# A change to a kernel

A Trainium2 kernel in raw Bass. Each change is traced through the code before it is run; then its result is given, and at the end why.

## The inputs

From the reference program:

~~~python
kernel_name = 'mk_decoder_preln_d1_seqx_r8_860fb2'
~~~

The reference program's inputs, by name, type and shape:

~~~text
x: float32 [32, 64, 256]
ctx_2048: float32 [32, 64, 256]
mask_BxS2_bk0: bool [32, 64]
L0_attn_Wqkv: float32 [768, 256]
L0_attn_bqkv: float32 [768]
L0_attn_Wout: float32 [256, 256]
L0_attn_bout: float32 [256]
L0_xattn_norm_w: float32 [256]
L0_xattn_wq: float32 [256, 256]
L0_xattn_wk: float32 [256, 256]
L0_xattn_wv: float32 [256, 256]
L0_xattn_wo: float32 [256, 256]
L0_xattn_wg: float32 [256, 256]
L0_ffn_gate_W: float32 [6, 256]
L0_ffn_W1: float32 [6, 256, 176]
L0_ffn_b1: float32 [6, 176]
L0_ffn_W2: float32 [6, 176, 256]
L0_ffn_b2: float32 [6, 256]
~~~

## The kernel

This version passes the check below. Parts that the changes do not touch are left out, as marked.

~~~python
from contextlib import ExitStack
import numpy as np
import concourse.bass as bass
from concourse import mybir
ALU = mybir.AluOpType
ACT = mybir.ActivationFunctionType
AX = mybir.AxisListType
F32 = mybir.dt.float32
U32 = mybir.dt.uint32
U8 = mybir.dt.uint8
B, S, H = 32, 64, 256
NH, HD = 16, 16
E, F, TOPK = 6, 176, 2
P = 128
KC = H // P
BT = P // S
T = B // BT
HP = NH // 2
HQ = P // (2 * HD)
FH = F // 2
VW = HD + 1
SELF, CROSS = 0, 1
HIDDEN = -1e30
FLOOR = -1e29
LN_EPS, RMS_EPS = 1e-5, 1e-6
C_IDENT = 0
C_CAUSAL = C_IDENT + P
C_HEADS = C_CAUSAL + S
C_IOTA = C_HEADS + 2 * S
C_TILE = C_IOTA + E
C_SPREAD = C_TILE + T
C_END = C_SPREAD + P
def shape_constants():
    c = np.zeros((P, C_END), np.float32)
    p = np.arange(P)
    c[:, C_IDENT:C_IDENT + P] = np.eye(P)
    c[:, C_CAUSAL:C_CAUSAL + S] = np.where(np.arange(S)[None] > (p % S)[:, None], HIDDEN, 0.0)
    for odd in range(2):
        c[:, C_HEADS + odd * S:C_HEADS + (odd + 1) * S] = ((p // HD % 2 == odd) * HD ** -0.5)[:, None]
    c[:, C_IOTA:C_IOTA + E] = np.arange(E)
    c[:B, C_TILE:C_TILE + T] = (p[:B, None] // BT == np.arange(T)[None])
    c[:B, C_SPREAD:C_SPREAD + P] = (p[:B, None] % BT == (p // S)[None])
    return c
def decoder_layer(nc, x, ctxT, hidden, consts, wqkvT, bqk_cols, bv_cols, woutT, bout, nw_cols, wqT, wkT, wvT, woT, wgT,
                  gateT, w1, b1, w2, b2, out):
    ctx = ExitStack()
    with ctx:
        def sb(name, shape, dt=F32):
            return ctx.enter_context(nc.sbuf_tensor(name, shape, dt))
        def sem(name):
            return ctx.enter_context(nc.semaphore(name))
        bank = [ctx.enter_context(nc.psum_tensor(f"bank{i}", [P, 512], F32)) for i in range(8)]
        X = sb("X", [P, T, H])
# ... lines 54 to 58 left out
        minus_half = sb("minus_half", [P, 1])
# ... lines 60 to 86 left out
        mx = [sb(f"mx{c}", [P, BT * HQ]) for c in range(KC)]
# ... lines 88 to 100 left out
        zt = [sb(f"zt{i}", [P, KC, P]) for i in range(2)]
        w1c = [sb(f"w1c{i}", [P, BT, TOPK, KC * F]) for i in range(2)]
        w2c = [sb(f"w2c{i}", [FH + 1, BT, TOPK, 2 * H]) for i in range(2)]
        logit = sb("logit", [B, 8])
        top = sb("top", [B, 8])
        ntop = sb("ntop", [B, 1])
        ex = sb("ex", [B, E])
        exs = sb("exs", [B, 2])
        prob = sb("prob", [B, 8])
        p8 = sb("p8", [B, 8])
        i8 = sb("i8", [B, 8], U32)
        i8f = sb("i8f", [B, TOPK])
        cs = sb("cs", [B, 2])
# ... lines 114 to 119 left out
        b1s = sb("b1s", [FH, B, TOPK, 2])
        hs = sb("hs", [P, TOPK * 2, FH])
        hb = [sb(f"hb{k}", [FH, 2, P]) for k in range(TOPK)]
        hT = [sb(f"hT{k}", [FH + 1, 2, P]) for k in range(TOPK)]
        part = sb("part", [P, H])
        res = [sb(f"res{i}", [P, H]) for i in range(2)]
        x_in0, x_in1, c_in, qkv_in, w_in, cross_in, ffn_in = (
            sem(n) for n in ("x_in0", "x_in1", "c_in", "qkv_in", "w_in", "cross_in", "ffn_in"))
        ctx_in = [sem(f"ctx_in{i}") for i in range(2)]
        setup_pool, setup_dve, bias_mm, bias_b, bias_ready = (
            sem(n) for n in ("setup_pool", "setup_dve", "bias_mm", "bias_b", "bias_ready"))
        six0_ready, mv0_ready, factor0 = sem("six0_ready"), sem("mv0_ready"), sem("factor0")
        six1_ready, mv1_ready = sem("six1_ready"), sem("mv1_ready")
        factor1 = [sem(f"factor1_{l}") for l in range(2)]
        mf_ready = [None] + [sem(f"mf_ready{l}") for l in (1, 2)]
        xn_ready, xb_ready = sem("xn_ready"), sem("xb_ready")
        x_done, xT_ready = sem("x_done"), sem("xT_ready")
        q_done, k_done, v_done, g_done = (sem(n) for n in ("q_done", "k_done", "v_done", "g_done"))
        q_ready, v_ready, th_ready = (
            sem(n) for n in ("q_ready", "v_ready", "th_ready"))
# ... lines 140 to 143 left out
        mx_kept = [sem(f"mx_kept{c}") for c in range(KC)]
        less = [sem(f"less{c}") for c in range(KC)]
        pr_ready = [sem(f"pr_ready{c}") for c in range(KC)]
        t_done = [sem(f"t_done{c}") for c in range(KC)]
        pT_ready = [sem(f"pT_ready{c}") for c in range(KC)]
        pv_done, sum_kept, sum_inv, on_ready = (sem(n) for n in ("pv_done", "sum_kept", "sum_inv", "on_ready"))
        o_done, oT_ready, wo_done, gate_done, x_ready = (
            sem(n) for n in ("o_done", "oT_ready", "wo_done", "gate_done", "x_ready"))
        z_ready, zt_done, zT_ready, zs_ready = (sem(n) for n in ("z_ready", "zt_done", "zT_ready", "zs_ready"))
        gate_dve, gate_pe, gate_act, irow_in = (sem(n) for n in ("gate_dve", "gate_pe", "gate_act", "irow_in"))
        w1_act, w1_pool, w2_dve = (sem(n) for n in ("w1_act", "w1_pool", "w2_dve"))
        w2_in = [sem(f"w2_in{i}") for i in range(2)]
        ht_done = [sem(f"ht_done{k}") for k in range(TOPK)]
        hb_ready = [sem(f"hb_ready{k}") for k in range(TOPK)]
        hT_ready = [sem(f"hT_ready{k}") for k in range(TOPK)]
        zt_kept, h_done, hs_ready, y_done, part_ready, res_ready = (
            sem(n) for n in ("zt_kept", "h_done", "hs_ready", "y_done", "part_ready", "res_ready"))
        stored = [sem(f"stored{i}") for i in range(2)]
        N_C, N_W, N_CROSS, N_FFN = 2, 6, 4, 6
        def reached(eng, s, n):
            if not isinstance(n, int) or n > 0:
                eng.wait_ge(s, n)
        def alone(eng, s):
            eng.wait_ge(s, 1)
        def held(eng, n):
            return n if isinstance(n, int) else eng.snap(eng.to_reg(n))
        def tile_of(buf, t):
            return buf[:, bass.ds(t, 1), :].rearrange("p a h -> p (a h)")
        def attention_steps(eng, step):
            step(-1, 1, SELF, None, None, None)
            step(0, 0, SELF, SELF, None, None)
            step(1, 1, SELF, SELF, SELF, None)
            step(2, 0, SELF, SELF, SELF, SELF)
            with eng.Fori(3, T - 2, 2) as j:
                step(j, 1, SELF, SELF, SELF, SELF)
                step(j + 1, 0, SELF, SELF, SELF, SELF)
            step(T - 1, 1, CROSS, SELF, SELF, SELF)
            step(T, 0, CROSS, CROSS, SELF, SELF)
            step(T + 1, 1, CROSS, CROSS, CROSS, SELF)
            step(T + 2, 0, CROSS, CROSS, CROSS, CROSS)
            step(T + 3, 1, CROSS, CROSS, CROSS, CROSS)
            step(T + 4, 0, CROSS, CROSS, CROSS, CROSS)
            with eng.Fori(T + 5, 2 * T - 2, 2) as j:
                step(j, 1, CROSS, CROSS, CROSS, CROSS)
                step(j + 1, 0, CROSS, CROSS, CROSS, CROSS)
            step(2 * T - 1, 1, None, CROSS, CROSS, CROSS)
            step(2 * T, 0, None, None, CROSS, CROSS)
            step(2 * T + 1, 1, None, None, None, CROSS)
            step(2 * T + 2, 0, None, None, None, None)
            step(2 * T + 3, 1, None, None, None, None)
        def z_tile(j, lc, behind):
            if not isinstance(j, int):
                return j - behind - T if lc == CROSS else None
            return j - behind - T if 0 <= j - behind - T < T else None
        def expert_steps(eng, step):
            step(-1, 1, True, False, False, False)
            step(0, 0, True, True, False, False)
            step(1, 1, True, True, True, False)
            step(2, 0, True, True, True, True)
            step(3, 1, True, True, True, True)
            with eng.Fori(4, T - 3, 2) as j:
                step(j, 0, True, True, True, True)
                step(j + 1, 1, True, True, True, True)
            step(T - 2, 0, True, True, True, True)
            step(T - 1, 1, False, True, True, True)
            step(T, 0, False, False, True, True)
            step(T + 1, 1, False, False, False, True)
        def expert_of(eng, t, b, k):
            return eng.value_load(irow[0:1, bass.ds(t * (BT * TOPK) + (b * TOPK + k), 1)], min_val=0, max_val=E - 1)
        def w1_of(e):
            return w1_sb[:, bass.ds(e, 1), :, :].rearrange("p e c f -> p (e c f)")
        def w2_of(e):
            return w2_sb[:, bass.ds(e, 1), :, :].rearrange("p e a h -> p (e a h)")
        block = ctx.enter_context(nc.Block())
        @block.sync
        def _(sp):
            xt = x.rearrange("(t p) h -> p t h", p=P)
            sp.dma_start(X[:, 0:2, :], xt[:, 0:2, :]).then_inc(x_in0, 16)
            sp.dma_start(wqkv_sb[:], wqkvT.rearrange("(c p) o -> p c o", p=P)).then_inc(qkv_in, 16)
            sp.dma_start(X[:, 2:T, :], xt[:, 2:T, :]).then_inc(x_in1, 16)
            sp.dma_start(wo_sb[SELF][:], woutT).then_inc(w_in, 16)
            sp.dma_start(wx["q"][:], wqT.rearrange("(c p) o -> p c o", p=P)).then_inc(w_in, 16)
            sp.dma_start(wx["g"][:], wgT.rearrange("(c p) o -> p c o", p=P)).then_inc(w_in, 16)
            def step(j, i, ln, la, lb, lc):
                if la == CROSS:
                    if not isinstance(j, int) or j > T + 1:
                        sp.wait_ge(v_done, j - 1)
                    sp.dma_start(cT[i][:], ctxT.rearrange("(c p) n -> p c n", p=P)[:, :, bass.ds((j - T) * P, P)]
                                 ).then_inc(ctx_in[i], 16)
                if isinstance(j, int) and j == T:
                    sp.dma_start(w1_sb[:], w1.rearrange("e (c p) f -> p e c f", p=P)).then_inc(ffn_in, 16)
                    sp.dma_start(w2_sb[0:FH, :, :, :], w2.rearrange("e (a p) h -> p e a h", p=FH)).then_inc(ffn_in, 16)
                    for a in range(2):
                        sp.dma_start(w2_sb[FH:FH + 1, :, a, :], b2.rearrange("(q e) h -> q e h", q=1)).then_inc(ffn_in, 16)
                    sp.dma_start(b1_sb[:], b1).then_inc(ffn_in, 16)
                    sp.dma_start(gw_sb[:], gateT.rearrange("(c p) e -> p c e", p=P)).then_inc(ffn_in, 16)
            attention_steps(sp, step)
            sp.wait_ge(gate_dve, 7)
            sp.dma_start(irow[:], i8[:, 0:TOPK]).then_inc(irow_in, 16)
            sp.wait_ge(irow_in, 16)
            sp.wait_ge(ffn_in, 16 * N_FFN)
            def expert_step(j, i, ahead, load, up, down):
                if load:
                    reached(sp, y_done, j - 1)
                    for k in range(TOPK):
                        sp.dma_start(w2c[i][:, 1, k, :], w2_of(expert_of(sp, j, 1, k))).then_inc(w2_in[i], 16)
                if down:
                    sp.wait_ge(res_ready, j - 1)
                    sp.dma_start(out[bass.ds((j - 2) * P, P), :], res[i][:]).then_inc(stored[i], 16)
            expert_steps(sp, expert_step)
            for i in range(2):
                sp.wait_ge(stored[i], 16 * (T // 2))
        @block.gpsimd
        def _(pool):
            pool.memset(minus_half[:], -0.5).then_inc(setup_pool, 1)
            pool.memset(ln_eps[:], LN_EPS).then_inc(setup_pool, 1)
            pool.memset(rms_eps[:], RMS_EPS).then_inc(setup_pool, 1)
            pool.memset(kd[:], 0.0).then_inc(setup_pool, 1)
            for i in range(2):
                pool.memset(vd[i][:], 0.0).then_inc(setup_pool, 1)
            pool.wait_ge(setup_pool, 6)
            for i in range(2):
                for b in range(BT):
                    pool.memset(vd[i][b * S:(b + 1) * S, :, b, HD:VW], 1.0).then_inc(setup_pool, 1)
            pool.wait_ge(setup_pool, 10)
            def step(j, i, ln, la, lb, lc):
                def entering_factor():
                    n = j + 1
                    pool.wait_ge(mv0_ready, n + 1)
                    pool.tensor_tensor(mv0[:, 3:4], mv0[:, 1:2], ln_eps[:], ALU.add).then_inc(factor0, 1)
                    pool.wait_ge(factor0, 2 * n + 1)
                    pool.tensor_tensor(mv0[:, 2:3], mv0[:, 3:4], minus_half[:], ALU.pow).then_inc(factor0, 1)
                def less_max(c):
                    t = j - 1
                    maxima = held(pool, t + 1)
                    if lb == CROSS:
                        alone(pool, setup_pool)
                    pool.wait_ge(mx_ready[c], maxima)
                    if lb == CROSS:
                        pool.tensor_scalar(mx[c][:], mx[c][:], FLOOR, None, ALU.max).then_inc(mx_kept[c], 1)
                        pool.wait_ge(mx_kept[c], t - T + 1)
                    s3 = sm[c][:].rearrange("p h b k -> p (h b) k")
                    pool.tensor_tensor(s3, s3, mx[c][:].unsqueeze(2).to_broadcast([P, BT * HQ, S]), ALU.subtract
                                       ).then_inc(less[c], 1)
                if lb is not None:
                    for c in range(KC):
                        less_max(c)
                if ln == SELF:
                    entering_factor()
                if lb == SELF:
                    t = j - 1
                    alone(pool, setup_pool)
                    if isinstance(j, int) and j == 1:
                        pool.wait_ge(bias_ready, 1)
                    pool.wait_ge(xn_ready, t + 1)
                    pool.tensor_tensor(tile_of(X, t), tile_of(X, t), bias_rows[:], ALU.add).then_inc(xb_ready, 1)
                if lc is not None:
                    t = j - 2
                    u = t - lc * T
                    chain, a, r, f = factor1[lc], mv1[:, 3:4], mv1[:, 1:2], mv1[:, 2:3]
                    per = 7 if lc == SELF else 2
                    pool.wait_ge(mv1_ready, t + 1)
                    pool.tensor_tensor(a, r, ln_eps[:], ALU.add).then_inc(chain, 1)
                    pool.wait_ge(chain, per * u + 1)
                    pool.tensor_tensor(f, a, minus_half[:], ALU.pow).then_inc(chain, 1)
                    if lc == SELF:
                        pool.wait_ge(chain, per * u + 2)
                        pool.tensor_tensor(a, r, f, ALU.mult).then_inc(chain, 1)
                        pool.wait_ge(chain, per * u + 3)
                        pool.tensor_tensor(a, a, f, ALU.mult).then_inc(chain, 1)
                        pool.wait_ge(chain, per * u + 4)
                        pool.tensor_tensor(a, a, rms_eps[:], ALU.add).then_inc(chain, 1)
                        pool.wait_ge(chain, per * u + 5)
                        pool.tensor_tensor(a, a, minus_half[:], ALU.pow).then_inc(chain, 1)
                        pool.wait_ge(chain, per * u + 6)
                        pool.tensor_tensor(f, f, a, ALU.mult).then_inc(chain, 1)
                    alone(pool, setup_pool)
                    pool.wait_ge(chain, per * u + per)
                    pool.tensor_copy(tile_of(mf[lc + 1], u), mv1[:, 0:3:2]).then_inc(mf_ready[lc + 1], 1)
            attention_steps(pool, step)
            def expert_step(j, i, ahead, load, up, down):
                if ahead:
                    n = j + 1
                    alone(pool, setup_pool)
                    reached(pool, h_done, j)
                    if isinstance(j, int) and j == -1:
                        pool.wait_ge(zT_ready, T)
                    pool.tensor_copy(zt[1 - i][:], zT[:, :, bass.ds(n * P, P)]).then_inc(zt_kept, 1)
                    if isinstance(j, int) and j == -1:
                        pool.wait_ge(irow_in, 16)
                        pool.wait_ge(ffn_in, 16 * N_FFN)
                    for k in range(TOPK):
                        ins = pool.tensor_copy(w1c[1 - i][:, 1, k, :], w1_of(expert_of(pool, n, 1, k)))
                    ins.then_inc(w1_pool, 1)
            expert_steps(pool, expert_step)
        @block.scalar
        def _(act):
            act.dma_start(const[:], consts).then_inc(c_in, 16)
            act.dma_start(bqk[:], bqk_cols).then_inc(c_in, 16)
            act.dma_start(bv[:], bv_cols).then_inc(w_in, 16)
            act.dma_start(nw[:], nw_cols).then_inc(w_in, 16)
            act.dma_start(bout_row[:], bout.rearrange("(a h) -> a h", a=1)).then_inc(w_in, 16)
            act.dma_start(hid8[:], hidden.rearrange("(a n) -> a n", a=1).to_broadcast([P, B * S])).then_inc(cross_in, 16)
            act.dma_start(wx["k"][:], wkT.rearrange("(c p) o -> p c o", p=P)).then_inc(cross_in, 16)
            act.dma_start(wx["v"][:], wvT.rearrange("(c p) o -> p c o", p=P)).then_inc(cross_in, 16)
            act.dma_start(wo_sb[CROSS][:], woT).then_inc(cross_in, 16)
            def step(j, i, ln, la, lb, lc):
                if isinstance(j, int) and j == 0:
                    act.wait_ge(c_in, 16 * N_C)
                    act.wait_ge(setup_pool, 10)
                if isinstance(j, int) and j == 2:
                    act.wait_ge(bias_mm, 1)
                    act.copy(bias_rows[:], bank[3][:, 0:H]).then_inc(bias_ready, 1)
                if lc is not None:
                    t = j - 2
                    for c in range(KC):
# ... lines 360 to 362 left out
                def keys(layer, t, c):
# ... lines 364 to 367 left out
                    for r in range(HQ):
                        rows = slice(r * 2 * HD, (r + 1) * 2 * HD)
                        k = bank[7][rows, c * P:(c + 1) * P]
                        if layer == SELF:
                            ins = act.activation(kd[rows, c, r, :], k, ACT.Identity, bias=bqk[rows, KC + c:KC + c + 1])
                        else:
                            ins = act.copy(kd[rows, c, r, :], k)
                    ins.then_inc(kd_ready[c], 1)
                if lb is not None:
                    keys(lb, j - 1, 1)
                if la is not None:
                    act.wait_ge(x_done, j + 1)
                    reached(act, v_done, j)
                    if la == CROSS:
                        reached(act, g_done, j - T)
                    if z_tile(j, lc, 4) is not None:
# ... lines 384 to 386 left out
                if tz is not None:
                    alone(act, setup_dve)
                    act.wait_ge(zt_done, tz + 1)
                    act.copy(zT[:, :, bass.ds(tz * P, P)], bank[2][:, H:2 * H].rearrange("p (c t) -> p c t", c=KC)
                             ).then_inc(zT_ready, 1)
                def softmax(c):
                    t = j - 1
                    act.wait_ge(less[c], t + 1)
                    reached(act, t_done[c], t)
                    act.activation(pr[c][:].rearrange("p h b k -> p (h b k)"), sm[c][:].rearrange("p h b k -> p (h b k)"),
                                   ACT.Exp).then_inc(pr_ready[c], 1)
                if lb is not None:
                    softmax(0)
                if lc is not None:
# ... lines 401 to 403 left out
                    act.copy(oT[:].rearrange("p h b q -> p b h q"), bank[2][:, 0:H].rearrange("p (b h q) -> p b h q", b=BT, h=2)
                             ).then_inc(oT_ready, 1)
                if la is not None:
                    keys(la, j, 0)
                if lb is not None:
                    softmax(1)
                if la is not None:
                    reached(act, pv_done, j - 1)
                    for b in range(BT):
                        rows = slice(b * S, (b + 1) * S)
                        ins = act.copy(vd[i][rows, :, b, 0:HD], bank[7][rows, H:2 * H].rearrange("p (h d) -> p h d", d=HD))
                    ins.then_inc(v_ready, 1)
                if la == CROSS:
                    act.wait_ge(g_done, j - T + 1)
                    reached(act, gate_done, j - T - 1)
                    act.activation(th[i][:], bank[6][:, H:2 * H], ACT.Tanh, scale=0.5).then_inc(th_ready, 1)
            attention_steps(act, step)
            act.wait_ge(gate_dve, 3)
            act.activation(ex[:], logit[:, 0:E], ACT.Exp, bias=ntop[:, 0:1], accum_out=exs[:, 0:1]).then_inc(gate_act, 1)
            act.wait_ge(irow_in, 16)
            act.wait_ge(ffn_in, 16 * N_FFN)
            def expert_step(j, i, ahead, load, up, down):
                if up:
                    t = j - 1
                    for k in range(TOPK):
                        act.wait_ge(hb_ready[k], t + 1)
                        reached(act, y_done, t)
                        act.activation(hT[k][0:FH, :, :].rearrange("p a t -> p (a t)"), hb[k][:].rearrange("p a t -> p (a t)"),
                                       ACT.Gelu).then_inc(hT_ready[k], 1)
                if load:
                    act.wait_ge(h_done, j + 1)
                    for k in range(TOPK):
                        reached(act, ht_done[k], j)
                    act.copy(hs[:].rearrange("p n f -> p (n f)"), bank[i][:, 0:TOPK * F]).then_inc(hs_ready, 1)
                if ahead:
                    alone(act, setup_dve)
                    reached(act, h_done, j)
                    for k in range(TOPK):
                        ins = act.copy(w1c[1 - i][:, 0, k, :], w1_of(expert_of(act, j + 1, 0, k)))
                    ins.then_inc(w1_act, 1)
            expert_steps(act, expert_step)
        @block.vector
        def _(dve):
            dve.memset(ones[:], 1.0).then_inc(setup_dve, 1)
            for k in range(TOPK):
                dve.memset(hT[k][:], 1.0).then_inc(setup_dve, 1)
            dve.memset(logit[:], HIDDEN).then_inc(setup_dve, 1)
            dve.memset(prob[:], -1.0).then_inc(setup_dve, 1)
            dve.wait_ge(setup_dve, 5)
            def fold():
                dve.wait_ge(w_in, 16 * N_W)
                for h in range(2):
                    ins = dve.tensor_scalar(bvb[:, h, :], ones[:], bv[:, h:h + 1], None, ALU.mult)
                ins.then_inc(bias_b, 1)
                for n in "qg":
                    for c in range(KC):
                        ins = dve.tensor_scalar(wx[n][:, c, :], wx[n][:, c, :], nw[:, c:c + 1], None, ALU.mult)
                ins.then_inc(bias_b, 1)
            def step(j, i, ln, la, lb, lc):
                if isinstance(j, int) and j == 1:
                    fold()
                def entering_stats():
                    n = j + 1
                    alone(dve, setup_dve)
                    if isinstance(j, int) and j < 2:
                        dve.wait_ge(*((x_in1, 16) if n > 1 else (x_in0, 16)))
                    reached(dve, mv0_ready, n)
                    dve.bn_stats(six0[:], tile_of(X, n)).then_inc(six0_ready, 1)
                def entering_mean():
                    n = j + 1
                    n1 = held(dve, n + 1)
                    alone(dve, setup_dve)
                    dve.wait_ge(six0_ready, n1)
                    reached(dve, xn_ready, n)
                    dve.bn_aggr(mv0[:, 0:2], six0[:]).then_inc(mv0_ready, 1)
                if isinstance(j, int) and j == T:
                    dve.wait_ge(cross_in, 16 * N_CROSS)
                    dve.tensor_scalar(hide[:], hid8[:], -1.0, -HIDDEN, ALU.add, ALU.mult).then_inc(setup_dve, 1)
                    dve.wait_ge(setup_dve, 6)
                def mask_and_max(c):
                    t = j - 1
                    scores = bank[4 + c][:].rearrange("p (b h k) -> p b h k", b=BT, h=HQ)
                    dve.wait_ge(s_done[c], t + 1)
                    reached(dve, pr_ready[c], t)
                    if lb == SELF:
                        m = causal.unsqueeze(1).to_broadcast([P, BT, S])
                    else:
                        m = hide[:, bass.ds((t - T) * P, P)].rearrange("p (b k) -> p b k", b=BT)
                    dve.tensor_tensor(sm[c][:].rearrange("p h b k -> p b h k"), scores,
                                      m.unsqueeze(2).to_broadcast([P, BT, HQ, S]), ALU.add).then_inc(masked[c], 1)
                    dve.wait_ge(masked[c], t + 1)
                    dve.tensor_reduce(mx[c][:], sm[c][:].rearrange("p h b k -> p (h b) k"), AX.X, ALU.max
                                      ).then_inc(mx_ready[c], 1)
                if lb is not None:
                    mask_and_max(0)
                if lc is not None:
                    t = j - 2
                    O = bank[3][:, 0:HP * BT * VW].rearrange("p (h b d) -> p h b d", h=HP, b=BT)
                    dve.wait_ge(pv_done, t + 1)
                    reached(dve, on_ready, t)
                    if lc == SELF:
                        dve.tensor_scalar(rsum[:], O[:, :, :, HD], 1.0, None, ALU.mult).then_inc(sum_kept, 1)
                    else:
                        dve.tensor_scalar(rsum[:], O[:, :, :, HD], 1e-30, 2.0, ALU.max, ALU.mult).then_inc(sum_kept, 1)
                    dve.wait_ge(sum_kept, t + 1)
# ... lines 509 to 511 left out
                    dve.tensor_tensor(on[:].rearrange("p b h d -> p h b d"), O[:, :, :, 0:HD],
                                      rinv[:].unsqueeze(3).to_broadcast([P, HP, BT, HD]), ALU.mult).then_inc(on_ready, 1)
                def queries():
                    if isinstance(j, int) and j == 0:
                        dve.wait_ge(c_in, 16 * N_C)
                    dve.wait_ge(q_done, j + 1)
                    reached(dve, s_done[1], j)
                    if la == SELF:
                        for c in range(KC):
                            for b in range(BT):
                                qc = bank[6][:, c * P + b * S:c * P + (b + 1) * S].unsqueeze(1).to_broadcast([P, 2, S])
                                ins = dve.scalar_tensor_tensor(out=qm[:, c, b, :, :], in0=qc, scalar=bqk[:, c:c + 1],
                                                               in1=heads, op0=ALU.add, op1=ALU.mult)
                    else:
                        qc = bank[6][:, 0:H].rearrange("p (n q) -> p n q", q=S)
                        ins = dve.tensor_tensor(qm[:].rearrange("p c b h q -> p (c b) h q"),
                                                qc.unsqueeze(2).to_broadcast([P, KC * BT, 2, S]),
                                                heads.unsqueeze(1).to_broadcast([P, KC * BT, 2, S]), ALU.mult)
                    ins.then_inc(q_ready, 1)
                if ln == SELF:
                    entering_stats()
                if lb is not None:
                    mask_and_max(1)
                if ln == SELF:
                    entering_mean()
                if la is not None:
                    queries()
                if ln is not None:
                    n = j + 1
                    reached(dve, x_done, n)
                    if ln == SELF:
                        dve.wait_ge(factor0, 2 * n + 2)
                        mean, factor = mv0[:, 0:1], mv0[:, 2:3]
                    else:
                        dve.wait_ge(mf_ready[1], n - T + 1)
                        mean, factor = tile_of(mf[1], n - T)[:, 0:1], tile_of(mf[1], n - T)[:, 1:2]
                    dve.tensor_scalar(xn[:], tile_of(X, n - ln * T), mean, factor, ALU.subtract, ALU.mult).then_inc(xn_ready, 1)
                tz = z_tile(j, lc, 3)
                if tz is not None:
                    m = tile_of(mf[2], tz)
                    dve.wait_ge(mf_ready[2], tz + 1)
                    reached(dve, zt_done, tz)
                    dve.tensor_scalar(zn[:], tile_of(X, tz), m[:, 0:1], m[:, 1:2], ALU.subtract, ALU.mult).then_inc(z_ready, 1)
                tz = z_tile(j, lc, 4)
                if tz is not None:
                    alone(dve, setup_dve)
                    dve.wait_ge(zT_ready, tz + 1)
                    zt = zT[:, :, bass.ds(tz * P, P)].rearrange("p c (b s) -> p c b s", b=BT)
                    dve.tensor_reduce(zsum[:, :, bass.ds(tz * BT, BT)], zt, AX.X, ALU.add).then_inc(zs_ready, 1)
                if lc is not None:
# ... lines 562 to 565 left out
                    if lc == SELF:
                        dve.wait_ge(xb_ready, t + 1)
                        dve.tensor_tensor(xt, wo, xt, ALU.add).then_inc(x_ready, 1)
                    else:
                        dve.wait_ge(th_ready, t - T + 1)
                        dve.scalar_tensor_tensor(out=gated[:], in0=th[i][:], scalar=1.0, in1=wo, op0=ALU.add, op1=ALU.mult
                                                 ).then_inc(gate_done, 1)
                        dve.wait_ge(gate_done, t - T + 1)
                        dve.tensor_tensor(xt, gated[:], xt, ALU.add).then_inc(x_ready, 1)
                    alone(dve, setup_dve)
                    dve.wait_ge(x_ready, t + 1)
                    dve.bn_stats(six1[:], xt).then_inc(six1_ready, 1)
                    if lc == SELF:
                        alone(dve, setup_dve)
                        reached(dve, mf_ready[1], t)
                    else:
                        dve.wait_ge(mf_ready[1], T)
                        reached(dve, mf_ready[2], t - T)
                    dve.wait_ge(six1_ready, t + 1)
                    dve.bn_aggr(mv1[:, 0:2], six1[:]).then_inc(mv1_ready, 1)
            attention_steps(dve, step)
            dve.wait_ge(gate_pe, 1)
            dve.tensor_scalar(logit[:, 0:E], bank[4][0:B, 0:E], 1.0 / S, None, ALU.mult).then_inc(gate_dve, 1)
            dve.wait_ge(gate_dve, 1)
            dve.max(top[:], logit[:]).then_inc(gate_dve, 1)
            dve.wait_ge(gate_dve, 2)
            dve.tensor_scalar(ntop[:], top[:, 0:1], -1.0, None, ALU.mult).then_inc(gate_dve, 1)
            dve.wait_ge(gate_act, 1)
            dve.reciprocal(exs[:, 1:2], exs[:, 0:1]).then_inc(gate_dve, 1)
            dve.wait_ge(gate_dve, 4)
            dve.tensor_scalar(prob[:, 0:E], ex[:], exs[:, 1:2], None, ALU.mult).then_inc(gate_dve, 1)
            dve.wait_ge(gate_dve, 5)
            dve.max(p8[:], prob[:]).then_inc(gate_dve, 1)
            dve.wait_ge(gate_dve, 6)
            dve.max_index(i8[:], p8[:], prob[:]).then_inc(gate_dve, 1)
            dve.tensor_tensor(cs[:, 0:1], p8[:, 0:1], p8[:, 1:2], ALU.add).then_inc(gate_dve, 1)
            dve.wait_ge(gate_dve, 8)
            dve.reciprocal(cs[:, 1:2], cs[:, 0:1]).then_inc(gate_dve, 1)
            dve.tensor_copy(i8f[:], i8[:, 0:TOPK]).then_inc(gate_dve, 1)
            dve.wait_ge(gate_dve, 10)
            dve.tensor_scalar(cw[:], p8[:, 0:TOPK], cs[:, 1:2], None, ALU.mult).then_inc(gate_dve, 1)
            for k in range(TOPK):
                ins = dve.tensor_scalar(pick[:, k, :], const[0:B, C_IOTA:C_IOTA + E], i8f[:, k:k + 1], None, ALU.is_equal)
            ins.then_inc(gate_dve, 1)
            dve.wait_ge(gate_dve, 12)
            dve.tensor_tensor(ctile[:], const[0:B, C_TILE:C_TILE + T].unsqueeze(2).to_broadcast([B, T, TOPK]),
                              cw[:].unsqueeze(1).to_broadcast([B, T, TOPK]), ALU.mult).then_inc(gate_dve, 1)
            dve.wait_ge(gate_pe, 2)
            dve.tensor_copy(pickT[:].rearrange("e k b -> e (k b)"), bank[5][0:E, 0:TOPK * B]).then_inc(gate_dve, 1)
            dve.wait_ge(gate_pe, 3)
            dve.tensor_copy(ctok[:].rearrange("p t k -> p (t k)"), bank[4][:, 0:T * TOPK]).then_inc(gate_dve, 1)
            dve.wait_ge(gate_pe, 4)
            dve.tensor_copy(b1s[:].rearrange("p b k a -> p a k b"),
                            bank[6][0:FH, 0:2 * TOPK * B].rearrange("p (a k b) -> p a k b", a=2, k=TOPK)).then_inc(gate_dve, 1)
            dve.wait_ge(gate_dve, 16)
            dve.wait_ge(irow_in, 16)
            dve.wait_ge(ffn_in, 16 * N_FFN)
            def expert_step(j, i, ahead, load, up, down):
                if up:
                    t = j - 1
                    for k in range(TOPK):
                        bias = b1s[:, bass.ds(t * BT, BT), k, :].rearrange("p b a -> p a b")
                        dve.wait_ge(ht_done[k], t + 1)
                        reached(dve, hT_ready[k], t)
                        dve.tensor_tensor(hb[k][:].rearrange("p a (b t) -> p a b t", b=BT),
                                          bank[2 + k][0:FH, 0:2 * P].rearrange("p (a b t) -> p a b t", b=BT, t=S),
                                          bias.unsqueeze(3).to_broadcast([FH, 2, BT, S]), ALU.add).then_inc(hb_ready[k], 1)
                if down:
                    t = j - 2
                    ct = tile_of(ctok, t)
                    dve.wait_ge(y_done, t + 1)
                    reached(dve, res_ready, t)
                    y = bank[4 + i]
                    dve.scalar_tensor_tensor(out=part[:], in0=y[:, 0:H], scalar=ct[:, 0:1], in1=tile_of(X, t),
                                             op0=ALU.mult, op1=ALU.add).then_inc(part_ready, 1)
                    dve.wait_ge(part_ready, t + 1)
                    if not isinstance(j, int) or j > 3:
                        dve.wait_ge(stored[i], 8 * (t - i))
                    dve.scalar_tensor_tensor(out=res[i][:], in0=y[:, H:2 * H], scalar=ct[:, 1:2], in1=part[:],
                                             op0=ALU.mult, op1=ALU.add).then_inc(res_ready, 1)
                if load:
                    alone(dve, setup_dve)
                    reached(dve, y_done, j - 1)
                    for k in range(TOPK):
                        ins = dve.tensor_copy(w2c[i][:, 0, k, :], w2_of(expert_of(dve, j, 0, k)))
                    ins.then_inc(w2_dve, 1)
            expert_steps(dve, expert_step)
        @block.tensor
        def _(pe):
            def constant_output():
                pe.wait_ge(w_in, 16 * N_W)
                pe.wait_ge(bias_b, 2)
                pe.matmul(bank[3][:, 0:H], ones[0:1, :], bout_row[:], start=True, stop=False)
                for h in range(2):
                    ins = pe.matmul(bank[3][:, 0:H], bvb[:, h, :], wo_sb[SELF][:, h, :], start=False, stop=(h == 1))
                ins.then_inc(bias_mm, 1)
            pe.wait_ge(c_in, 16 * N_C)
            def step(j, i, ln, la, lb, lc):
                if lc is not None:
                    t = j - 2
# ... lines 666 to 684 left out
                def scores(c):
                    t = j - 1
                    if c == 0:
                        pe.wait_ge(q_ready, t + 1)
                    pe.wait_ge(kd_ready[c], t + 1)
                    reached(pe, masked[c], t)
                    for b in range(BT):
                        ins = pe.matmul(bank[4 + c][:, b * HQ * S:(b + 1) * HQ * S], qm[:, c, b, :, :].rearrange("p h q -> p (h q)"),
                                        kd[:, c, :, b * S:(b + 1) * S], start=True, stop=True)
                    ins.then_inc(s_done[c], 1)
                if lb is not None:
                    scores(0)
                if lc is not None:
                    t = j - 2
                    pe.wait_ge(v_ready, t + 1)
                    if isinstance(j, int) and j == 2:
                        pe.wait_ge(bias_ready, 1)
                    reached(pe, x_ready, t)
                    for c in range(KC):
# ... lines 704 to 713 left out
                def outputs_transposed():
                    t = j - 2
                    pe.wait_ge(on_ready, t + 1)
                    if la is not None:
                        pe.wait_ge(xT_ready, j + 1)
                    if tz is not None:
                        pe.wait_ge(zT_ready, tz + 1)
                    for b in range(BT):
                        ins = pe.transpose(bank[2][:, b * P:(b + 1) * P], on[:, b, :, :].rearrange("p h d -> p (h d)"), ident)
                    ins.then_inc(o_done, 1)
                def queries():
                    reached(pe, q_ready, j)
                    if la == CROSS:
                        reached(pe, th_ready, j - T)
                    for o in range(KC):
                        for c in range(KC):
                            ins = pe.matmul(bank[6][:, o * P:(o + 1) * P], wq[:, c, o * P:(o + 1) * P], xnT[:, c, :],
                                            start=(c == 0), stop=(c == KC - 1))
                    ins.then_inc(q_done, 1)
                if la is not None:
# ... lines 734 to 749 left out
                    ins.then_inc(k_done, 1)
                    if la == CROSS:
                        queries()
                        if lc is not None:
                            outputs_transposed()
                    for c in range(KC):
                        ins = pe.matmul(bank[7][:, H:2 * H], source[:, c, :], wv[:, c, :], start=(c == 0), stop=(c == KC - 1))
                    ins.then_inc(v_done, 1)
                if lc is not None and la != CROSS:
                    outputs_transposed()
                if la == SELF:
                    queries()
                if lc is not None:
                    pe.wait_ge(oT_ready, t + 1)
# ... lines 764 to 766 left out
                    ins.then_inc(wo_done, 1)
                if la == CROSS:
                    pe.wait_ge(q_ready, j + 1)
                    for c in range(KC):
                        ins = pe.matmul(bank[6][:, H:2 * H], xnT[:, c, :], wx["g"][:, c, :], start=(c == 0), stop=(c == KC - 1))
                    ins.then_inc(g_done, 1)
                if isinstance(j, int) and j == 1:
                    constant_output()
            attention_steps(pe, step)
            pe.wait_ge(zs_ready, T)
            pe.wait_ge(ffn_in, 16 * N_FFN)
            for c in range(KC):
                ins = pe.matmul(bank[4][0:B, 0:E], zsum[:, c, :], gw_sb[:, c, :], start=(c == 0), stop=(c == KC - 1))
            ins.then_inc(gate_pe, 1)
            pe.wait_ge(gate_dve, 13)
            for k in range(TOPK):
                ins = pe.transpose(bank[5][0:E, k * B:(k + 1) * B], pick[:, k, :], ident[0:B, 0:B])
            ins.then_inc(gate_pe, 1)
            pe.matmul(bank[4][:, 0:T * TOPK], const[0:B, C_SPREAD:C_SPREAD + P], ctile[:].rearrange("p t k -> p (t k)"),
                      start=True, stop=True).then_inc(gate_pe, 1)
            pe.wait_ge(gate_dve, 14)
            for a in range(2):
                ins = pe.matmul(bank[6][0:FH, a * TOPK * B:(a + 1) * TOPK * B], b1_sb[:, a * FH:(a + 1) * FH],
                                pickT[:].rearrange("e k b -> e (k b)"), start=True, stop=True)
            ins.then_inc(gate_pe, 1)
            def expert_step(j, i, ahead, load, up, down):
                if up:
                    t = j - 1
                    pe.wait_ge(hs_ready, t + 1)
                    for k in range(TOPK):
                        reached(pe, hb_ready[k], t)
                        for a in range(2):
                            ins = pe.transpose(bank[2 + k][0:FH, a * P:(a + 1) * P], hs[:, k * 2 + a, :], ident)
                        ins.then_inc(ht_done[k], 1)
                if load:
                    pe.wait_ge(zt_kept, j + 1)
                    pe.wait_ge(w1_act, j + 1)
                    pe.wait_ge(w1_pool, j + 1)
                    reached(pe, hs_ready, j - 1)
                    for k in range(TOPK):
                        for c in range(KC):
                            for b in range(BT):
                                ins = pe.matmul(bank[i][b * S:(b + 1) * S, k * F:(k + 1) * F], zt[i][:, c, b * S:(b + 1) * S],
                                                w1c[i][:, b, k, c * F:(c + 1) * F], start=(c == 0), stop=(c == KC - 1))
                    ins.then_inc(h_done, 1)
                if up:
                    if isinstance(j, int) and j == 1:
                        pe.wait_ge(gate_dve, 16)
                    pe.wait_ge(w2_dve, t + 1)
                    pe.wait_ge(w2_in[1 - i], 8 * TOPK * (t - (1 - i)) + 16 * TOPK)
                    reached(pe, res_ready, t - 1)
                    for k in range(TOPK):
                        pe.wait_ge(hT_ready[k], t + 1)
                        for a in range(2):
                            for b in range(BT):
                                rows = FH + 1 if a == 0 else FH
                                ins = pe.matmul(bank[5 - i][b * S:(b + 1) * S, k * H:(k + 1) * H],
                                                hT[k][0:rows, a, b * S:(b + 1) * S],
                                                w2c[1 - i][0:rows, b, k, a * H:(a + 1) * H], start=(a == 0), stop=(a == 1))
                    ins.then_inc(y_done, 1)
            expert_steps(pe, expert_step)
def kernel(x, ctx_2048, mask_BxS2_bk0, L0_attn_Wqkv, L0_attn_bqkv, L0_attn_Wout, L0_attn_bout, L0_xattn_norm_w,
# ... lines 829 to 832 left out
    def turned(w):
        return np.ascontiguousarray(np.asarray(w).T)
    def by_heads(w):
        return np.ascontiguousarray(np.asarray(w).T.reshape(HP, 2, HD, H).transpose(0, 2, 1, 3).reshape(P, 2, H))
# ... lines 837 to 860 left out
    args = [nc.dram_tensor(n, a.shape, mybir.dt.from_np(a.dtype), kind="ExternalInput").ap() for n, a in arrays.items()]
    out = nc.dram_tensor("out", (B * S, H), F32, kind="ExternalOutput").ap()
# ... lines 863 to 866 left out
~~~

## The check

Each version is built for the chip and then run in the instruction-level simulator with its race detector on. The run must end, and the outputs must be finite and agree with the reference within bounds. A version can fail by a data race, a semaphore race, a deadlock, NaN or inf, wrong values, a read of memory that it has not written, or a refusal by the build. The simulator fills memory that was never written with NaN and refuses most reads of bytes that still belong to an earlier tile. The race detector takes semaphore waits and drains, with what follows from them, as order. Queue order serves between TensorE's matmuls and transposes, except in the row-tile case below; on another engine it does not order a compute instruction's write after an earlier compute instruction's read, whatever the distance. It also counts as data races, when nothing orders them, two engines on one PSUM bank and 32-partition quadrant, reads included; two matmuls from different row tiles of one tiling mode into one bank and quadrant; and two Pool instructions in which different Q7 cores both read or both write the same 16 partitions, the cores being counted from each operand's start partition. A wait on an engine's compute instruction covers its earlier compute instructions. Most reads of SBUF or PSUM bytes last written under another tensor's name are refused, padding included.

## Change 1, to the kernel above

~~~diff
--- before.py
+++ after.py
@@ -126,8 +126,8 @@
         x_in0, x_in1, c_in, qkv_in, w_in, cross_in, ffn_in = (
             sem(n) for n in ("x_in0", "x_in1", "c_in", "qkv_in", "w_in", "cross_in", "ffn_in"))
         ctx_in = [sem(f"ctx_in{i}") for i in range(2)]
-        setup_pool, setup_dve, bias_mm, bias_b, bias_ready = (
-            sem(n) for n in ("setup_pool", "setup_dve", "bias_mm", "bias_b", "bias_ready"))
+        setup_pool, setup_dve, setup_act, bias_mm, bias_b, bias_ready = (
+            sem(n) for n in ("setup_pool", "setup_dve", "setup_act", "bias_mm", "bias_b", "bias_ready"))
         six0_ready, mv0_ready, factor0 = sem("six0_ready"), sem("mv0_ready"), sem("factor0")
         six1_ready, mv1_ready = sem("six1_ready"), sem("mv1_ready")
         factor1 = [sem(f"factor1_{l}") for l in range(2)]
@@ -150,8 +150,9 @@
         o_done, oT_ready, wo_done, gate_done, x_ready = (
             sem(n) for n in ("o_done", "oT_ready", "wo_done", "gate_done", "x_ready"))
         z_ready, zt_done, zT_ready, zs_ready = (sem(n) for n in ("z_ready", "zt_done", "zT_ready", "zs_ready"))
-        gate_dve, gate_pe, gate_act, irow_in = (sem(n) for n in ("gate_dve", "gate_pe", "gate_act", "irow_in"))
-        w1_act, w1_pool, w2_dve = (sem(n) for n in ("w1_act", "w1_pool", "w2_dve"))
+        gate_dve, gate_pe, gate_act, index_ready, irow_in = (
+            sem(n) for n in ("gate_dve", "gate_pe", "gate_act", "index_ready", "irow_in"))
+        w1_first, w1_second, w2_dve = (sem(n) for n in ("w1_first", "w1_second", "w2_dve"))
         w2_in = [sem(f"w2_in{i}") for i in range(2)]
         ht_done = [sem(f"ht_done{k}") for k in range(TOPK)]
         hb_ready = [sem(f"hb_ready{k}") for k in range(TOPK)]
@@ -238,7 +239,7 @@
                     sp.dma_start(b1_sb[:], b1).then_inc(ffn_in, 16)
                     sp.dma_start(gw_sb[:], gateT.rearrange("(c p) e -> p c e", p=P)).then_inc(ffn_in, 16)
             attention_steps(sp, step)
-            sp.wait_ge(gate_dve, 7)
+            sp.wait_ge(index_ready, 1)
             sp.dma_start(irow[:], i8[:, 0:TOPK]).then_inc(irow_in, 16)
             sp.wait_ge(irow_in, 16)
             sp.wait_ge(ffn_in, 16 * N_FFN)
@@ -326,15 +327,17 @@
                     n = j + 1
                     alone(pool, setup_pool)
                     reached(pool, h_done, j)
-                    if isinstance(j, int) and j == -1:
+                    first = isinstance(j, int) and j == -1
+                    if first:
                         pool.wait_ge(zT_ready, T)
                     pool.tensor_copy(zt[1 - i][:], zT[:, :, bass.ds(n * P, P)]).then_inc(zt_kept, 1)
-                    if isinstance(j, int) and j == -1:
+                    if first:
                         pool.wait_ge(irow_in, 16)
                         pool.wait_ge(ffn_in, 16 * N_FFN)
-                    for k in range(TOPK):
-                        ins = pool.tensor_copy(w1c[1 - i][:, 1, k, :], w1_of(expert_of(pool, n, 1, k)))
-                    ins.then_inc(w1_pool, 1)
+                    if not first:
+                        for k in range(TOPK):
+                            ins = pool.tensor_copy(w1c[1 - i][:, 1, k, :], w1_of(expert_of(pool, n, 1, k)))
+                        ins.then_inc(w1_second, 1)
             expert_steps(pool, expert_step)
         @block.scalar
         def _(act):
@@ -347,6 +350,8 @@
             act.dma_start(wx["k"][:], wkT.rearrange("(c p) o -> p c o", p=P)).then_inc(cross_in, 16)
             act.dma_start(wx["v"][:], wvT.rearrange("(c p) o -> p c o", p=P)).then_inc(cross_in, 16)
             act.dma_start(wo_sb[CROSS][:], woT).then_inc(cross_in, 16)
+            act.wait_ge(setup_pool, 1)
+            act.activation(mx[0][:, 0:1], minus_half[:], ACT.Exp).then_inc(setup_act, 1)
             def step(j, i, ln, la, lb, lc):
                 if isinstance(j, int) and j == 0:
                     act.wait_ge(c_in, 16 * N_C)
@@ -440,7 +445,7 @@
                     reached(act, h_done, j)
                     for k in range(TOPK):
                         ins = act.copy(w1c[1 - i][:, 0, k, :], w1_of(expert_of(act, j + 1, 0, k)))
-                    ins.then_inc(w1_act, 1)
+                    ins.then_inc(w1_first, 1)
             expert_steps(act, expert_step)
         @block.vector
         def _(dve):
@@ -534,9 +539,7 @@
                     mask_and_max(1)
                 if ln == SELF:
                     entering_mean()
-                if la is not None:
-                    queries()
-                if ln is not None:
+                def normed():
                     n = j + 1
                     reached(dve, x_done, n)
                     if ln == SELF:
@@ -546,6 +549,13 @@
                         dve.wait_ge(mf_ready[1], n - T + 1)
                         mean, factor = tile_of(mf[1], n - T)[:, 0:1], tile_of(mf[1], n - T)[:, 1:2]
                     dve.tensor_scalar(xn[:], tile_of(X, n - ln * T), mean, factor, ALU.subtract, ALU.mult).then_inc(xn_ready, 1)
+                first = isinstance(j, int) and j == 0
+                if first:
+                    normed()
+                if la is not None:
+                    queries()
+                if ln is not None and not first:
+                    normed()
                 tz = z_tile(j, lc, 3)
                 if tz is not None:
                     m = tile_of(mf[2], tz)
@@ -589,6 +599,7 @@
             dve.wait_ge(gate_dve, 1)
             dve.max(top[:], logit[:]).then_inc(gate_dve, 1)
             dve.wait_ge(gate_dve, 2)
+            dve.max_index(i8[:], top[:], logit[:]).then_inc(index_ready, 1)
             dve.tensor_scalar(ntop[:], top[:, 0:1], -1.0, None, ALU.mult).then_inc(gate_dve, 1)
             dve.wait_ge(gate_act, 1)
             dve.reciprocal(exs[:, 1:2], exs[:, 0:1]).then_inc(gate_dve, 1)
@@ -597,17 +608,17 @@
             dve.wait_ge(gate_dve, 5)
             dve.max(p8[:], prob[:]).then_inc(gate_dve, 1)
             dve.wait_ge(gate_dve, 6)
-            dve.max_index(i8[:], p8[:], prob[:]).then_inc(gate_dve, 1)
             dve.tensor_tensor(cs[:, 0:1], p8[:, 0:1], p8[:, 1:2], ALU.add).then_inc(gate_dve, 1)
-            dve.wait_ge(gate_dve, 8)
+            dve.wait_ge(gate_dve, 7)
             dve.reciprocal(cs[:, 1:2], cs[:, 0:1]).then_inc(gate_dve, 1)
+            dve.wait_ge(index_ready, 1)
             dve.tensor_copy(i8f[:], i8[:, 0:TOPK]).then_inc(gate_dve, 1)
-            dve.wait_ge(gate_dve, 10)
+            dve.wait_ge(gate_dve, 9)
             dve.tensor_scalar(cw[:], p8[:, 0:TOPK], cs[:, 1:2], None, ALU.mult).then_inc(gate_dve, 1)
             for k in range(TOPK):
                 ins = dve.tensor_scalar(pick[:, k, :], const[0:B, C_IOTA:C_IOTA + E], i8f[:, k:k + 1], None, ALU.is_equal)
             ins.then_inc(gate_dve, 1)
-            dve.wait_ge(gate_dve, 12)
+            dve.wait_ge(gate_dve, 11)
             dve.tensor_tensor(ctile[:], const[0:B, C_TILE:C_TILE + T].unsqueeze(2).to_broadcast([B, T, TOPK]),
                               cw[:].unsqueeze(1).to_broadcast([B, T, TOPK]), ALU.mult).then_inc(gate_dve, 1)
             dve.wait_ge(gate_pe, 2)
@@ -617,9 +628,12 @@
             dve.wait_ge(gate_pe, 4)
             dve.tensor_copy(b1s[:].rearrange("p b k a -> p a k b"),
                             bank[6][0:FH, 0:2 * TOPK * B].rearrange("p (a k b) -> p a k b", a=2, k=TOPK)).then_inc(gate_dve, 1)
-            dve.wait_ge(gate_dve, 16)
+            dve.wait_ge(gate_dve, 15)
             dve.wait_ge(irow_in, 16)
             dve.wait_ge(ffn_in, 16 * N_FFN)
+            for k in range(TOPK):
+                ins = dve.tensor_copy(w1c[0][:, 1, k, :], w1_of(expert_of(dve, 0, 1, k)))
+            ins.then_inc(w1_second, 1)
             def expert_step(j, i, ahead, load, up, down):
                 if up:
                     t = j - 1
@@ -778,13 +792,13 @@
             for c in range(KC):
                 ins = pe.matmul(bank[4][0:B, 0:E], zsum[:, c, :], gw_sb[:, c, :], start=(c == 0), stop=(c == KC - 1))
             ins.then_inc(gate_pe, 1)
-            pe.wait_ge(gate_dve, 13)
+            pe.wait_ge(gate_dve, 12)
             for k in range(TOPK):
                 ins = pe.transpose(bank[5][0:E, k * B:(k + 1) * B], pick[:, k, :], ident[0:B, 0:B])
             ins.then_inc(gate_pe, 1)
             pe.matmul(bank[4][:, 0:T * TOPK], const[0:B, C_SPREAD:C_SPREAD + P], ctile[:].rearrange("p t k -> p (t k)"),
                       start=True, stop=True).then_inc(gate_pe, 1)
-            pe.wait_ge(gate_dve, 14)
+            pe.wait_ge(gate_dve, 13)
             for a in range(2):
                 ins = pe.matmul(bank[6][0:FH, a * TOPK * B:(a + 1) * TOPK * B], b1_sb[:, a * FH:(a + 1) * FH],
                                 pickT[:].rearrange("e k b -> e (k b)"), start=True, stop=True)
@@ -800,8 +814,8 @@
                         ins.then_inc(ht_done[k], 1)
                 if load:
                     pe.wait_ge(zt_kept, j + 1)
-                    pe.wait_ge(w1_act, j + 1)
-                    pe.wait_ge(w1_pool, j + 1)
+                    pe.wait_ge(w1_first, j + 1)
+                    pe.wait_ge(w1_second, j + 1)
                     reached(pe, hs_ready, j - 1)
                     for k in range(TOPK):
                         for c in range(KC):
@@ -811,7 +825,7 @@
                     ins.then_inc(h_done, 1)
                 if up:
                     if isinstance(j, int) and j == 1:
-                        pe.wait_ge(gate_dve, 16)
+                        pe.wait_ge(gate_dve, 15)
                     pe.wait_ge(w2_dve, t + 1)
                     pe.wait_ge(w2_in[1 - i], 8 * TOPK * (t - (1 - i)) + 16 * TOPK)
                     reached(pe, res_ready, t - 1)
~~~

### Trace

1. The hunks in order.
   - Semaphore names: adds `setup_act` and `index_ready`; `w1_act` and `w1_pool` become `w1_first` and `w1_second`.
   - Sync: the irow DMA waits on `index_ready` 1 instead of `gate_dve` 7.
   - Pool: at j = -1 it no longer copies `w1c[0][:, 1]`; later trips increment `w1_second`.
   - Scalar: early Exp from `minus_half` into `mx[0][:, 0:1]`; `w1_first` takes the place of `w1_act`.
   - Vector, attention: at j = 0 `normed()` runs before `queries()`.
   - Vector, gate: `max_index` takes `top` and `logit`, increments `index_ready`; later `gate_dve` counts drop by one.
   - Vector, expert start: copies `w1c[0][:, 1, k, :]` and increments `w1_second`.
   - Tensor: `gate_dve` waits become 12, 13 and 15; load waits on `w1_first` and `w1_second`.

2. Early Exp. It reads `minus_half` after `act.wait_ge(setup_pool, 1)`, whose first increment is the memset of that buffer, all increments coming from Pool. It writes column 0 of `mx[0]`. Does the later Vector `tensor_reduce` into `mx[0]` race with it? At j = 1 Vector waits `s_done[0]` 1. PE raises that after `pe.wait_ge(kd_ready[0], 1)`, which Scalar's `keys(la, 0, 0)` raises after the Exp on the same engine, and a wait on an instruction covers earlier ones. The write is ordered before the reduce. Nobody waits on `setup_act`, which harms nothing.

3. `normed()` first at j = 0. Here n = 1, so it waits `x_done` 1 and `factor0` 4. `x_done` 1 is PE's transpose of tile 0, fed by `xn_ready` 1 from step -1. `factor0` 4 comes from Pool's `entering_factor` at j = 0, after `mv0_ready` 2, which `entering_mean()` raises earlier in this Vector step. Neither needs `q_ready` 1, as far as the printed lines show (part of the PE step is left out), so no cycle is visible. `xn` is overwritten after `x_done` 1. The `c_in` wait stays inside `queries()`, and `normed()` here reads only `X` and `mv0`, and writes `xn`.
   Does anyone lean on `xn_ready` 2 to cover queries 0? Queries read `bank[6]`, and PE's next write of it is behind `reached(pe, q_ready, j)` with j = 1; `scores` waits `q_ready` as well. No printed reader is exposed.

4. `max_index` on logits. `top` is the sorted maximum of `logit`, read after `gate_dve` 2. `logit` is 8 wide, columns 6 and 7 holding -1e30 from the memset. The first two indices are those of the two largest logits, below 6, and the exp followed by a positive scale keeps that order, so `p8` pairs with them. `i8` is written once. Sync waits for `index_ready` 1 and Vector waits for it before `i8f`.

5. `gate_dve` recount: logit 1, top 2, ntop 3, reciprocal 4, prob 5, p8 6, cs sum 7, cs reciprocal 8, i8f 9, cw 10, pick 11, ctile 12, pickT 13, ctok 14, b1s 15. Waits: Scalar's 3 covers ntop; Vector's 7 covers the sum, 9 covers reciprocal and i8f, 11 covers cw; PE's 12 covers pick and ctile, 13 covers pickT; the final 15 on both engines covers ctok and b1s. All agree.

6. The moved w1 copy. The slot is right: at j = -1, i = 1, so `w1c[1 - i]` is `w1c[0]`, and Vector writes `w1c[0][:, 1, k, :]` with `expert_of(dve, 0, 1, k)`. `irow` and `w1_sb` are covered by `irow_in` and `ffn_in`. Scalar writes only `[:, 0]`, other bytes.

7. Who increments `w1_second`? Vector once, for tile 0; Pool at j = 0 for tile 1, at j = 1 for tile 2, and so on. PE's load at j = 0 waits `w1_second` 1, at j = 1 waits 2. In the former version all increments came from Pool in order, so count 1 meant tile 0. Can Pool's first increment come before Vector's?
   Pool's chain at j = -1 is `zT_ready` T, the zt copy, `irow_in` 16 and `ffn_in`. It goes on to j = 0, where n = 1 and the guard is `reached(pool, h_done, j)` with j = 0. `reached` emits nothing for an integer n that is not above 0. `alone(pool, setup_pool)` was met long ago. So Pool copies `zt[1]` and then `w1c[1][:, 1, k, :]` and increments `w1_second`, with no wait on Vector after `index_ready`.

8. Vector's chain: after `index_ready` come ntop, Scalar's Exp, the reciprocal, prob, max, cs, cw, pick, ctile, three PE round trips (`gate_pe` 2, 3, 4), `dve.wait_ge(gate_dve, 15)`, `irow_in`, and only then the two copies and the increment. Nothing in that chain waits on Pool's step 0, and nothing in Pool's step 0 waits on that chain. The two increments are unordered, in both directions.

9. Is PE's load at j = 0 held by something else that implies Vector's copy? Its waits are `zt_kept` 1 (Pool), `w1_first` 1 (Scalar), `w1_second` 1 and none for `hs_ready` since j - 1 = -1. PE has passed `gate_dve` 13 before that; its wait for 15 sits under `up` at j = 1. So if Pool increments first, `pe.wait_ge(w1_second, 1)` is met by the tile 1 copy while `w1c[0][:, 1]` may still be unwritten, and the matmuls for b = 1 read it. At j = 1 the wait for 2 needs both increments, and from j = 1 on Pool waits `h_done` 1, so later trips are in order.
   Could Pool's slower start save it in practice? Timing is not an order, and the wait for 1 has two unordered increments that can meet it on any schedule.

10. Remaining places. `w1_first` still has one incrementer, Scalar, at j = -1 onward. Removing Pool's first copy drops no wait: `irow_in` and `ffn_in` remain in its step -1. Moving the irow DMA earlier drops only cover of the middle gate values, and those have their own `gate_dve` waits.

11. Weighing. The early Exp, the reordered `normed()`, the new index source and the recount all hold. The fault is the shared `w1_second`: Vector's tile 0 increment and Pool's tile 1 increment are unordered, and PE's wait for 1 can be met by either. The following read of `w1c[0][:, 1]` is then a possible data race or unwritten read, but the wait comes before the matmul and its ambiguity is there on every schedule. The forecast is a semaphore race at PE's first load, ahead of the data race that it would cause.

Verdict before the run: it fails with a semaphore race (chance of passing: 4 in 100).

### Result

The version read memory that it had not written, or went out of bounds.

~~~text
RuntimeError: Attempt to read data for sbuf tensor w1c0 (id: 65) accessed memory that's uninitialized
~~~

## Trying a fix

Steps 7 to 9 found it. `w1c0` is `w1c[0]`: Pool's tile 1 increment met `pe.wait_ge(w1_second, 1)` before Vector wrote `w1c[0][:, 1]`, which the b = 1 matmuls read. Pool must wait for Vector's increment before its own; one wait at j = 0 orders every later count.

~~~diff
--- before.py
+++ after.py
@@ -336,4 +336,6 @@
                         pool.wait_ge(ffn_in, 16 * N_FFN)
                     if not first:
+                        if isinstance(j, int) and j == 0:
+                            pool.wait_ge(w1_second, 1)
                         for k in range(TOPK):
                             ins = pool.tensor_copy(w1c[1 - i][:, 1, k, :], w1_of(expert_of(pool, n, 1, k)))
~~~

Pool's first increment of `w1_second` now follows Vector's, so count 1 means tile 0 and count 2 means tiles 0 and 1. Vector's chain up to its copy needs nothing from Pool's step 0, so the new wait closes no cycle. The counts stay as they are. The remaining risk is a race that the early stop hid. Chance of passing: 90 in 100.

The patched version passed the check.

The run confirms that the wait clears the refused read and that no hidden race shows; nothing ran on a chip. It adds more order than needed: Pool's tile 1 copies also wait for Vector's gate chain, though only the increment needed holding. "Pool must wait for Vector's increment" is too strong: a semaphore of Vector's own would serve.

## Why change 1 failed

The rule comes from the code: a count on a shared semaphore does not tell whose increment it was when either of two unordered increments can meet it. A second increment is safe when it is ordered after the wait, or after the increment that the wait counted; Pool's was neither. Before the change Pool made both, in order.

A chip could be harmed: engines are ordered only by semaphores, so PE could take stale bytes for tile 0 (not run).

The trace in hindsight. The fault was found in steps 7 to 9; the class was wrong. Step 11 says "the wait comes before the matmul and its ambiguity is there on every schedule" and so ranks the semaphore race first. It assumed, unchecked, that the detector reports an ambiguous wait when the wait is met. In this run the refused read stopped the simulator.

The printed code pointed that way: after `index_ready`, Vector has ntop, Scalar's Exp, the gate arithmetic and three PE answers (`gate_pe` 2, 3, 4) before its copy, while Pool needs only the irow DMA and its copies. Step 9 set this aside with "Timing is not an order", yet which check speaks first depends on it. Nothing printed earlier wrote `w1c[0][:, 1]`, so a PE that passed early would read unwritten memory. The order of the checker's reports is not itself printed.

Step 9 is also wrong that "the wait for 2 needs both increments" and that later trips are in order. If Pool's tile 1 increment meets the wait for 1, PE can raise `h_done` 1, and Pool's tile 2 increment then makes the count 2 without Vector's. Pool's tile 2 copy into `w1c[0][:, 1]` is then unordered with Vector's tile 0 copy into the same bytes. The patch closes this too, since Pool's first increment waits for Vector's.

The counts in step 5 and the early Exp in step 2 hold, and the patched version passed with both in place.

To carry over. When the first trip of a copy moves to another engine, check whether both engines then increment one semaphore and whether a wait can be met by the wrong one. If the bytes it guards have had no earlier write, expect an unwritten read as the likely first report when the moved copy sits behind the longer chain.
